# A change to a kernel

A Trainium2 kernel in raw Bass. Each change is traced through the code before it is run; then its result is given, and at the end why.

## The inputs

From the reference program:

~~~python
kernel_name = 'mk_adaln_ffn_d2_seqx_r8_ae1ce8'
~~~

The reference program's inputs, by name, type and shape:

~~~text
x: float32 [64, 32, 512]
cond_128: float32 [64, 128]
fside_S_0: float32 [32]
L0_cond_W0: float32 [128, 128]
L0_cond_b0: float32 [128]
L0_cond_W1: float32 [128, 128]
L0_cond_b1: float32 [128]
L0_cond_W2: float32 [128, 8]
L0_cond_b2: float32 [8]
L0_cond_weight: float32 [8, 32, 32, 1]
L0_cond_bias_k: float32 [8, 32]
L0_ffn_gate_q: int32 [1376, 512]
L0_ffn_gate_scale: float32 [1376]
L0_ffn_gate_A: float32 [512, 32]
L0_ffn_gate_B: float32 [32, 1376]
L0_ffn_up_q: int32 [1376, 512]
L0_ffn_up_scale: float32 [1376]
L0_ffn_up_A: float32 [512, 32]
L0_ffn_up_B: float32 [32, 1376]
L0_ffn_down_q: int32 [512, 1376]
L0_ffn_down_scale: float32 [512]
L0_ffn_down_A: float32 [1376, 32]
L0_ffn_down_B: float32 [32, 512]
L1_cond_weight: float32 [32, 8, 9]
L1_cond_c_weight: float32 [32, 128]
L1_ffn_weight: float32 [512, 512]
~~~

## The kernel

This version passes the check below. Parts that the changes do not touch are left out, as marked.

~~~python
from contextlib import ExitStack
import concourse.bass as bass
from concourse import mybir
F32 = mybir.dt.float32
F32R = mybir.dt.float32r
BF16 = mybir.dt.bfloat16
I32 = mybir.dt.int32
U16 = mybir.dt.uint16
ACT = mybir.ActivationFunctionType
ALU = mybir.AluOpType
AX_X = mybir.AxisListType.X
P = 128
B, S, H = 64, 32, 512
TOKENS = B * S
I = 1376
R = 32
EXPERTS = 8
TAPS, PAD = 9, 4
CONV_GROUPS = 4
Q_ZERO, Q_STEP, LR_SCALE = 7.5, 0.005, 0.02
FP8_MAX, AMAX_MIN = 448.0, 1e-12
HC = H // P
IC = -(-I // P)
GROUPS = TOKENS // P
GB = P // S
TILE = 512
TILES = TOKENS // TILE
TG = TILE // P
PAIRS = B // 2
CG = S // CONV_GROUPS
RING = 8
STACKED = 3
EXP_MASK = 0x7F80
E4M3_MIN_NORMAL = 2.0 ** -6
ROUND_AT_3_BITS = 1.5 * 2.0 ** 20
COND_WIDTHS = (B, P, P, EXPERTS, 1, 1, EXPERTS)
COND_AT = tuple(sum(COND_WIDTHS[:n]) for n in range(len(COND_WIDTHS)))
COND_COLS = sum(COND_WIDTHS)
OB = P // S
def width(ic):
    return min(P, I - ic * P)
def build(nc, x, cond_pack, cond_w, bias_k, gate_q, up_q, gate_s, up_s,
          lr_a, gate_b, up_b, down_q, down_s, down_a, down_b, conv_w, ctx_w, fside, ffn_w,
          block_mask, ident_in, sel_in, out):
    with ExitStack() as ctx:
        def sb(name, shape, dt, stack=ctx):
            return stack.enter_context(nc.sbuf_tensor(name, shape, dt))
        def sem(name):
            return ctx.enter_context(nc.semaphore(name))
        ps = ctx.enter_context(nc.psum_tensor("ps", [P, 8, 512], F32))
        x_nat = sb("x_nat", [P, GROUPS, H], F32)
        conv_wt = sb("conv_wt", [P, TAPS, P], F32R)
        ctx_bias = sb("ctx_bias", [P, PAIRS], F32)
        ident = sb("ident", [P, P], F32)
        ones = sb("ones", [P, P], F32)
        y_buf = sb("y_buf", [P, 2, H], F32)
        small = sb("small", [P, 64], F32)
        amax = sb("amax", [P, GROUPS + 2], F32)
        x1_hi = sb("x1_hi", [P, HC, TILE], F32R)
        x1_lo = sb("x1_lo", [P, HC, TILE], F32R)
        down_w = sb("down_w", [P, IC, H], F32R)
        gate_b4 = sb("gate_b4", [P, I], F32R)
        up_b4 = sb("up_b4", [P, I], F32R)
        down_b4 = sb("down_b4", [P, H], F32R)
# ... lines 65 to 113 left out
        phase2 = ExitStack()
        t_t = sb("t_t", [P, HC, TOKENS], F32, phase2)
        stacked = [sb(f"stacked{n}", [P, H + 2 * PAD], F32R, phase2) for n in range(STACKED)]
        conv_part = sb("conv_part", [64, 2, H], F32, phase2)
        z_buf = sb("z_buf", [P, 2, H], F32, phase2)
        ffn_f = sb("ffn_f", [P, HC * H], F32, phase2)
        ffn_q = sb("ffn_q", [P, HC * H], BF16, phase2)
        v16 = sb("v16", [P, 2, H], BF16, phase2)
        e16 = sb("e16", [P, 2, H], BF16, phase2)
        m16 = sb("m16", [P, 2, H], BF16, phase2)
        v_plus = sb("v_plus", [P, 2, H], F32, phase2)
        q_raw = sb("q_raw", [P, 2, H], BF16, phase2)
        q_fp8 = sb("q_fp8", [P, 2, H], BF16, phase2)
        o_buf = sb("o_buf", [P, 4, H], F32, phase2)
        phase2.close()
        cond_in = sem("cond_in")
        mixw_in = sem("mixw_in")
        x_in = [sem(f"x_in{t}") for t in range(TILES)]
        lr_in = sem("lr_in")
        lrb_in = sem("lrb_in")
        scale_in = sem("scale_in")
        down_in = sem("down_in")
        conv_in = sem("conv_in")
        q_in = [sem(f"q_in{n}") for n in range(RING)]
        ffn_in = sem("ffn_in")
        out_done = [sem(f"out_done{n}") for n in range(4)]
        const_set = sem("const_set")
        mix_zero = sem("mix_zero")
        h0_mm, h0_act = sem("h0_mm"), sem("h0_act")
        h1_mm, h1_act = sem("h1_mm"), sem("h1_act")
        logit_mm = sem("logit_mm")
        soft = sem("soft")
# ... lines 146 to 175 left out
        z_tr, tt_ready, amax_ready = sem("z_tr"), sem("tt_ready"), sem("amax_ready")
        wmax, wmax_tr, wsc_mm = sem("wmax"), sem("wmax_tr"), sem("wsc_mm")
        xmax, xmax_tr, xsc_mm = sem("xmax"), sem("xmax_tr"), sem("xsc_mm")
        scales_ready = sem("scales_ready")
        v_ready, exp_ready, m_ready = sem("v_ready"), sem("exp_ready"), sem("m_ready")
        wq_step = sem("wq_step")
        ffn_ready, v_plus_ready, q_raw_ready = sem("ffn_ready"), sem("v_plus_ready"), sem("q_raw_ready")
        q_fp8_ready = sem("q_fp8_ready")
        ffn_mm, o_ready = sem("ffn_mm"), sem("o_ready")
        slots = [("gate", ic) if m == 0 else ("up", ic) for ic in range(IC) for m in range(2)]
        slots += [("down", ic) for ic in range(IC)]
        def slot_width(n):
            kind, ic = slots[n]
            return H if kind == "down" else HC * width(ic)
        def slot(n):
            return x_nat[:, GROUPS - RING + n % RING, 0:slot_width(n)].bitcast(I32)
        def slot_dram(n):
            kind, ic = slots[n]
            a = {"gate": gate_q, "up": up_q, "down": down_q}[kind]
            return a[:, H * ic:H * ic + slot_width(n)]
        def slot_weights(n):
            kind, ic = slots[n]
            w = {"gate": gate_w[:], "up": up_w[:], "down": down_w[:].rearrange("p c n -> p (c n)")}[kind]
            return w[:, H * ic:H * ic + slot_width(n)]
        def bank(ic, n):
            return 4 * (ic % 2) + n
        split_buf = [a_buf[:, 1, :], b_buf[:, 1, :], a_buf[:, 0, :], b_buf[:, 0, :]]
        p_hi, p_lo = h_hi[:, IC - 2, :], h_lo[:, IC - 2, :]
        t4 = [h_hi[:, IC - 1, :], h_lo[:, IC - 1, :]]
        def plain(ap):
            return ap.bitcast(F32)
        def x_tile(dram, t):
            return dram[t * TILE:(t + 1) * TILE, :].rearrange("(g p) h -> p g h", p=P)
        def spread_mix(copy, q, args):
            for b in range(GB):
                src = ps[q * S:(q + 1) * S, 5, :].rearrange("p (o g b) -> p b g o", g=GROUPS, b=GB)[:, b]
                dst = mix[b * S:(b + 1) * S, :, b * S:(b + 1) * S].rearrange("p g (o q) -> p q g o", q=OB)[:, q]
                last = copy(dst, src, *args)
            return last
        block = ctx.enter_context(nc.Block())
        @block.sync
        def _(sp):
            sp.dma_start(cond_in_sb[:], cond_pack).then_inc(cond_in, 16)
            sp.dma_start(cond_w_sb[:].rearrange("k o p -> k (o p)"), cond_w).then_inc(mixw_in, 16)
            sp.dma_start(bias_k_sb[:], bias_k).then_inc(mixw_in, 16)
            sp.dma_start(ident[:], ident_in).then_inc(lr_in, 16)
            sp.dma_start(stage_sel[:].rearrange("p m q -> p (m q)"), sel_in).then_inc(lr_in, 16)
            sp.dma_start(stage_lr_a[:].rearrange("p c m r -> p (c m r)"), lr_a).then_inc(lr_in, 16)
            sp.dma_start(stage_gate_b[:], gate_b).then_inc(lrb_in, 16)
            sp.dma_start(stage_up_b[:], up_b).then_inc(lrb_in, 16)
            sp.dma_start(x_nat[:, 0:TG, :], x_tile(x, 0)).then_inc(x_in[0], 16)
            def load_slot(n):
                if n >= RING:
                    sp.wait_ge(q_ready, n - RING + 1)
                sp.dma_start(slot(n), slot_dram(n)).then_inc(q_in[n % RING], 16)
            for n in range(4):
                load_slot(n)
            sp.dma_start(gate_sc[:], gate_s).then_inc(scale_in, 16)
            sp.dma_start(up_sc[:], up_s).then_inc(scale_in, 16)
            for n in range(4, RING):
                load_slot(n)
            sp.dma_start(down_sb[:], down_s).then_inc(down_in, 16)
            sp.dma_start(stage_down_a[:].rearrange("p c r -> p (c r)"), down_a).then_inc(down_in, 16)
            sp.dma_start(stage_down_b[:], down_b).then_inc(down_in, 16)
            sp.dma_start(stage_conv[:].rearrange("p t o -> p (t o)"), conv_w).then_inc(conv_in, 16)
            sp.dma_start(stage_mask[:], block_mask).then_inc(conv_in, 16)
            sp.dma_start(stage_side[:], fside).then_inc(conv_in, 16)
            sp.dma_start(stage_ctx_w[:], ctx_w).then_inc(conv_in, 16)
            for n in range(RING, 2 * IC):
                load_slot(n)
            sp.dma_start(x_nat[:, TG:2 * TG, :], x_tile(x, 1)).then_inc(x_in[1], 16)
            for n in range(2 * IC, 3 * IC):
                load_slot(n)
            sp.wait_ge(q_ready, 3 * IC)
            for t in range(2, TILES):
                sp.dma_start(x_nat[:, t * TG:(t + 1) * TG, :], x_tile(x, t)).then_inc(x_in[t], 16)
            sp.wait_ge(down_mm, TILES * TG)
            sp.dma_start(ffn_f[:], ffn_w).then_inc(ffn_in, 16)
            for g in range(GROUPS):
                sp.wait_ge(o_ready, g + 1)
                sp.dma_start(out[g * P:(g + 1) * P, :], o_buf[:, g % 4, :]).then_inc(out_done[g % 4], 16)
            for n in range(4):
                sp.wait_ge(out_done[n], 16 * GROUPS // 4)
        @block.tensor
        def _(pe):
            mm = nc.tensor.matmul
            pe.wait_ge(cond_in, 16)
            mm(ps[:, 0, 0:B], w0_sb, cond_sb, start=True, stop=True).then_inc(h0_mm, 1)
            pe.wait_ge(h0_act, 1)
            mm(ps[:, 1, 0:B], w1_sb, h0[:], start=True, stop=True).then_inc(h1_mm, 1)
            pe.wait_ge(h1_act, 1)
            mm(ps[0:B, 2, 0:EXPERTS], h1[:], w2_sb, start=True, stop=True).then_inc(logit_mm, 1)
            pe.wait_ge(soft, 4)
            pe.wait_ge(lr_in, 3 * 16)
# ... lines 270 to 272 left out
            for o in range(S // OB):
                last = mm(ps[:, 5, o * B:(o + 1) * B], cond_w_sb[:, o, :], att_t[:], start=True, stop=True)
            last.then_inc(mix_mm, 1)
            def mixed_bias(t):
                mm(ps[:, 4 + t, :], ones[0:EXPERTS, :],
                   att_bias[:].rearrange("k b s -> k (b s)")[:, t * TILE:(t + 1) * TILE],
                   start=True, stop=True).then_inc(aggb_mm, 1)
            pe.wait_ge(const_set, 1)
            pe.wait_ge(att_ready, 2)
            mixed_bias(0)
            def condition(t):
                pe.wait_ge(x_in[t], 16)
                for c in range(HC):
                    for g in range(t * TG, (t + 1) * TG):
                        last = mm(ps[:, c, (g % TG) * P:(g % TG + 1) * P], x_nat[:, g, c * P:(c + 1) * P],
                                  mix[:, g, :], start=True, stop=True)
                    last.then_inc(cond_mm, 1)
                    yield
            def down_low_rank_turn(t, j):
                n = t * TG + j
                pe.wait_ge(rep_ready, n + 1)
                nc.tensor.transpose(ps[:, 6 + j % 2, P:2 * P], t_rep[:, j % 2].rearrange("p m r -> p (m r)"),
                                    ident[:]).then_inc(rep_tr, 1)
            def down_low_rank(t, j):
                n = t * TG + j
                pe.wait_ge(t4d_hi_ready, n + 1)
                pe.wait_ge(t4d_lo_ready, n + 1)
                mm(ps[:, 6 + j % 2, :], t4d[:, j % 2, :], down_b4[:], start=True, stop=True).then_inc(down_l_mm, 1)
# ... lines 301 to 324 left out
            def quantised(t, ic, m):
                if t == 0:
                    pe.wait_ge(q_ready, 2 * ic + m + 1)
                w = (gate_w, up_w)[m]
                k = width(ic)
                for c in range(HC):
                    for part in (x1_hi, x1_lo):
                        last = mm(ps[0:k, bank(ic, 2 * m), :], w[:, H * ic + c * k:H * ic + (c + 1) * k],
                                  part[:, c, :], start=c == 0 and part is x1_hi, stop=c == HC - 1 and part is x1_lo)
                last.then_inc(q_mm, 1)
            def low_rank(t, ic, m):
                w = (gate_b4, up_b4)[m]
                mm(ps[0:width(ic), bank(ic, 2 * m + 1), :], w[:, ic * P:ic * P + width(ic)], t4[m],
                   start=True, stop=True).then_inc(l_mm, 1)
# ... lines 339 to 400 left out
            def turn(g):
                pe.wait_ge(z_ready, 2 * g + 2)
                if g >= 2:
                    pe.wait_ge(tt_ready, g - 1)
                for c in range(HC):
                    last = nc.tensor.transpose(ps[:, 4 + g % 2, c * P:(c + 1) * P],
                                               z_buf[:, g % 2, c * P:(c + 1) * P], ident[:])
                last.then_inc(z_tr, 1)
            def spread_scale(maxima, tr_sem, row_sem, mm_sem, col, row):
                pe.wait_ge(maxima, 1)
                nc.tensor.transpose(ps[0:1, 6, 0:P], amax[:, col:col + 1], ident[:]).then_inc(tr_sem, 1)
                pe.wait_ge(row_sem, 5)
                mm(ps[:, 7, 0:2], ones[0:1, :], small[0:1, row:row + 2], start=True, stop=True).then_inc(mm_sem, 1)
            for p in range(PAIRS):
                pe.wait_ge(stack_hi_ready, p + 1)
# ... lines 416 to 418 left out
                for k in range(TAPS):
                    last = mm(ps[:, p % 4, :], conv_wt[:, k, :], stacked[p % STACKED][:, k:k + H],
                              start=k == 0, stop=k == TAPS - 1)
                last.then_inc(conv_mm, 1)
                if p == 0:
                    down_low_rank_turn(TILES - 1, TG - 1)
                if p == 1:
                    down_low_rank(TILES - 1, TG - 1)
                if p % 2 == 0 and p >= 2:
                    turn(p // 2 - 1)
                if p == 4:
                    spread_scale(wmax, wmax_tr, wmax, wsc_mm, GROUPS, 0)
            turn(GROUPS - 1)
            spread_scale(xmax, xmax_tr, xmax, xsc_mm, GROUPS + 1, 8)
            pe.wait_ge(ffn_ready, HC)
            for g in range(GROUPS):
                pe.wait_ge(q_fp8_ready, g + 1)
                if g >= 4:
                    pe.wait_ge(o_ready, g - 3)
                for c in range(HC):
                    last = mm(ps[:, g % 4, :], q_fp8[:, g % 2, c * P:(c + 1) * P], ffn_q[:, c * H:(c + 1) * H],
                              start=c == 0, stop=c == HC - 1)
                last.then_inc(ffn_mm, 1)
        @block.scalar
        def _(act):
            copy, activation = ACT.Copy, nc.scalar.activation
            act.wait_ge(cond_in, 16)
            act.wait_ge(h0_mm, 1)
            activation(h0[:], ps[:, 0, 0:B], ACT.Gelu, bias=b0_sb).then_inc(h0_act, 1)
            act.wait_ge(h1_mm, 1)
            activation(h1[:], ps[:, 1, 0:B], ACT.Gelu, bias=b1_sb).then_inc(h1_act, 1)
            act.wait_ge(soft, 2)
            activation(probs[:], logits[:], ACT.Exp, bias=stat[:, 0:1], accum_out=stat[:, 1:2]).then_inc(exp_done, 1)
            act.wait_ge(lr_in, 3 * 16)
            activation(sel[:], stage_sel[:], copy)
            activation(lr_a_w[:, :, :, 0, :], stage_lr_a[:], copy).then_inc(lra_hi, 1)
            act.wait_ge(mix_mm, 1)
            act.wait_ge(mix_zero, 1)
            for q in range(2, OB):
                last = spread_mix(activation, q, (copy,))
            last.then_inc(mix_ready, 1)
            def split_mixed(t):
                for c in range(HC):
                    act.wait_ge(xs_ready, t * HC + c + 1)
                    activation(x1_hi[:, c, :], split_buf[c], copy).then_inc(x1_hi_ready, 1)
            def keep_bias(t):
                act.wait_ge(aggb_mm, t + 1)
                activation(agg_b[:, t * TILE:(t + 1) * TILE], ps[:, 4 + t, :], copy).then_inc(aggb_ready, 1)
            keep_bias(0)
            act.wait_ge(lrb_in, 2 * 16)
            activation(gate_b4[:], stage_gate_b[:], copy).then_inc(lrb_hi, 1)
            activation(up_b4[:], stage_up_b[:], copy).then_inc(lrb_hi, 1)
            split_mixed(0)
            for t in range(1, TILES):
# ... lines 473 to 479 left out
            def down_part(t, j):
                act.wait_ge(down_mm, t * TG + j + 1)
                activation(t_part[:, j % 2, :], ps[:, 6 + j % 2, R:2 * R], copy,
                           scale=LR_SCALE).then_inc(part_ready, 1)
            def down_t4(t, j):
                act.wait_ge(rep_tr, t * TG + j + 1)
                activation(t4d[:, j % 2, :], ps[:, 6 + j % 2, P:2 * P], copy).then_inc(t4d_hi_ready, 1)
            def h_high(t, ic):
                n = t * IC + ic
                act.wait_ge(h_ready, n + 1)
                k = width(ic)
                activation(h_hi[0:k, ic, :], a_buf[0:k, ic % 2, :], copy).then_inc(h_hi_ready, 1)
            def stack_high(p):
                r0, g = 64 * (p % 2), p // 2
                act.wait_ge(x2_ready, g + 1)
                if p >= STACKED:
                    act.wait_ge(conv_mm, p - STACKED + 1)
                activation(stacked[p % STACKED][r0:r0 + 64, PAD:PAD + H], x_nat[r0:r0 + 64, g, :],
                           copy).then_inc(stack_hi_ready, 1)
            for t in range(TILES):
# ... lines 500 to 505 left out
                for ic in range(IC):
# ... lines 507 to 509 left out
                    if ic >= 2:
                        act.wait_ge(h_lo_ready, n - 1)
                    activation(a_buf[0:k, ic % 2, :], ps[0:k, bank(ic, 0), :], copy,
                               scale=gate_sc[0:k, ic:ic + 1]).then_inc(ag_ready, 1)
                    act.wait_ge(q_mm, 2 * n + 2)
                    activation(b_buf[0:k, ic % 2, :], ps[0:k, bank(ic, 2), :], copy,
                               scale=up_sc[0:k, ic:ic + 1]).then_inc(au_ready, 1)
                    if ic == 0:
                        for m in range(2):
                            act.wait_ge(sel_mm, 2 * t + m + 1)
                            activation(t4[m], ps[:, bank(1, 2 * m + 1), :], copy).then_inc(t4_hi_ready, 1)
                    if ic >= 1:
                        h_high(t, ic - 1)
                    act.wait_ge(g_ready, n + 1)
                    activation(a_buf[0:k, ic % 2, :], a_buf[0:k, ic % 2, :], ACT.Silu).then_inc(silu_ready, 1)
                h_high(t, IC - 1)
# ... lines 526 to 534 left out
            def keep_turned(g):
                act.wait_ge(z_tr, g + 1)
                activation(t_t[:, :, g * P:(g + 1) * P], ps[:, 4 + g % 2, :].rearrange("p (c q) -> p c q", c=HC),
                           copy).then_inc(tt_ready, 1)
            for p in range(PAIRS):
                if 1 <= p < PAIRS - STACKED + 1:
                    stack_high(p + STACKED - 1)
                if p == 1:
                    down_t4(TILES - 1, TG - 1)
                act.wait_ge(conv_mm, p + 1)
                if p >= 2:
                    act.wait_ge(z_ready, p - 1)
                activation(conv_part[:, p % 2, :], ps[64:P, p % 4, :], ACT.Identity,
                           bias=ctx_bias[64:P, p:p + 1]).then_inc(part_out, 1)
                if p % 2 == 1 and p >= 3:
                    keep_turned(p // 2 - 1)
            keep_turned(GROUPS - 1)
            act.wait_ge(scales_ready, 3)
            for g in range(GROUPS):
                if g >= 2:
                    act.wait_ge(exp_ready, g - 1)
                activation(v16[:, g % 2, :].rearrange("p (c q) -> p c q", c=HC), t_t[:, :, g * P:(g + 1) * P], copy,
                           scale=small[:, 16:17]).then_inc(v_ready, 1)
        @block.gpsimd
        def _(pool):
            nc.gpsimd.memset(mix[:], 0.0).then_inc(mix_zero, 1)
            for m, (w, st) in enumerate(((gate_b4, stage_gate_b), (up_b4, stage_up_b))):
                pool.wait_ge(lrb_hi, m + 1)
                for q in (1, 3):
                    rows = slice(q * S, (q + 1) * S)
                    last = nc.gpsimd.tensor_tensor(w[rows, :], st[rows, :], plain(w[rows, :]), ALU.subtract)
                last.then_inc(lrb_ready, 1)
            for t in range(TILES):
                for ic in range(IC):
                    n = t * IC + ic
                    k = width(ic)
                    pool.wait_ge(h_hi_ready, n + 1)
                    nc.gpsimd.tensor_tensor(h_lo[0:k, ic, :], a_buf[0:k, ic % 2, :], plain(h_hi[0:k, ic, :]),
                                            ALU.subtract).then_inc(h_lo_ready, 1)
                    if ic == 1 and t > 0:
                        n = t * TG - 1
                        pool.wait_ge(y_ready, n + 1)
                        nc.gpsimd.tensor_tensor(x_nat[:, n, :], y_buf[:, n % 2, :], x_nat[:, n, :],
                                                ALU.add).then_inc(x2_ready, 1)
                for j in range(TG - 1 if t + 1 < TILES else TG):
                    n = t * TG + j
                    pool.wait_ge(y_ready, n + 1)
                    nc.gpsimd.tensor_tensor(x_nat[:, n, :], y_buf[:, j % 2, :], x_nat[:, n, :],
                                            ALU.add).then_inc(x2_ready, 1)
            for g in range(GROUPS):
                pool.wait_ge(v_plus_ready, g + 1)
                if g >= 2:
                    pool.wait_ge(q_fp8_ready, g - 1)
                nc.gpsimd.tensor_tensor(q_raw[:, g % 2, :], v_plus[:, g % 2, :], m16[:, g % 2, :],
                                        ALU.subtract).then_inc(q_raw_ready, 1)
        @block.vector
        def _(dve):
            v = nc.vector
            v.memset(ones[:], 1.0).then_inc(const_set, 1)
            dve.wait_ge(cond_in, 16)
            dve.wait_ge(logit_mm, 1)
            v.tensor_tensor(logits[:], ps[0:B, 2, 0:EXPERTS], b2_sb, ALU.add).then_inc(soft, 1)
            dve.wait_ge(soft, 1)
            v.tensor_reduce(stat[:, 0:1], logits[:], AX_X, ALU.max, negate=True).then_inc(soft, 1)
            dve.wait_ge(exp_done, 1)
            v.reciprocal(stat[:, 2:3], stat[:, 1:2]).then_inc(soft, 1)
            dve.wait_ge(soft, 3)
            v.tensor_scalar(att[:], probs[:], stat[:, 2:3], None, ALU.mult).then_inc(soft, 1)
            dve.wait_ge(att_tr, 1)
            v.tensor_copy(att_t[:], ps[0:EXPERTS, 3, 0:B]).then_inc(att_ready, 1)
            dve.wait_ge(att_ready, 1)
            dve.wait_ge(mixw_in, 2 * 16)
            def expert_bias(b0, b1):
                v.tensor_tensor(att_bias[:, b0:b1], att_t[:, b0:b1].unsqueeze(2).to_broadcast([EXPERTS, b1 - b0, S]),
                                bias_k_sb[:].unsqueeze(1).to_broadcast([EXPERTS, b1 - b0, S]),
                                ALU.mult).then_inc(att_ready, 1)
            expert_bias(0, TILE // S)
            dve.wait_ge(mix_mm, 1)
            dve.wait_ge(mix_zero, 1)
            for q in range(2):
                last = spread_mix(v.tensor_copy, q, ())
            last.then_inc(mix_ready, 1)
            expert_bias(TILE // S, B)
            def convert(n):
                dve.wait_ge(q_in[n % RING], 16 * (n // RING + 1))
                v.tensor_scalar(slot_weights(n), slot(n), Q_ZERO, None, ALU.subtract).then_inc(q_ready, 1)
            def split_mixed(t):
                for c in range(HC):
                    dve.wait_ge(cond_mm, t * HC + c + 1)
                    v.tensor_tensor(split_buf[c], ps[:, c, :], agg_b[:, t * TILE:(t + 1) * TILE],
                                    ALU.add).then_inc(xs_ready, 1)
                    if c > 0:
                        split_low(t, c - 1)
                split_low(t, HC - 1)
            def split_low(t, c):
                dve.wait_ge(x1_hi_ready, t * HC + c + 1)
                v.tensor_tensor(x1_lo[:, c, :], split_buf[c], plain(x1_hi[:, c, :]),
                                ALU.subtract).then_inc(x1_lo_ready, 1)
# ... lines 633 to 662 left out
            def down_rep(t, j):
                n = t * TG + j
                dve.wait_ge(part_ready, n + 1)
                v.scalar_tensor_tensor(t_rep[:, j % 2], ps[:, 6 + j % 2, 0:R].unsqueeze(1).to_broadcast([P, 4, R]),
                                       LR_SCALE, t_part[:, j % 2].unsqueeze(1).to_broadcast([P, 4, R]),
                                       ALU.mult, ALU.add).then_inc(rep_ready, 1)
            def down_scaled(t, j):
                n = t * TG + j
                if n >= 2:
                    dve.wait_ge(x2_ready, n - 1)
                v.tensor_tensor(y_buf[:, j % 2, :], ps[:, 4 + j % 2, :], down_sb[:], ALU.mult).then_inc(yq_ready, 1)
            def down_t4(t, j):
                dve.wait_ge(t4d_hi_ready, t * TG + j + 1)
                v.tensor_tensor(t4d[64:P, j % 2, :], ps[64:P, 6 + j % 2, P:2 * P], plain(t4d[64:P, j % 2, :]),
                                ALU.subtract).then_inc(t4d_lo_ready, 1)
            def down_sum(t, j):
                n = t * TG + j
                dve.wait_ge(down_l_mm, n + 1)
                dve.wait_ge(yq_ready, n + 1)
                v.tensor_tensor(y_buf[:, j % 2, :], ps[:, 6 + j % 2, :], y_buf[:, j % 2, :],
                                ALU.add).then_inc(y_ready, 1)
            def stack_low(p):
                r0, g = 64 * (p % 2), p // 2
                dve.wait_ge(stack_hi_ready, p + 1)
                s = stacked[p % STACKED]
                v.tensor_tensor(s[64 - r0:P - r0, PAD:PAD + H], x_nat[r0:r0 + 64, g, :],
                                plain(s[r0:r0 + 64, PAD:PAD + H]), ALU.subtract).then_inc(stack_lo_ready, 1)
            for t in range(TILES):
# ... lines 691 to 701 left out
                for ic in range(IC):
# ... lines 703 to 715 left out
                    dve.wait_ge(l_mm, 2 * n + 2)
                    v.tensor_tensor(b, ps[0:k, bank(ic, 3), :], b, ALU.add).then_inc(u_ready, 1)
                    dve.wait_ge(silu_ready, n + 1)
                    dve.wait_ge(u_ready, n + 1)
                    v.tensor_tensor(a, a, b, ALU.mult).then_inc(h_ready, 1)
                if t == 0:
                    for later in range(2 * IC + 4, 3 * IC):
# ... lines 723 to 737 left out
            def scale_from(maxima, tr_sem, row):
                dve.wait_ge(tr_sem, 1)
                largest = small[0:1, row + 2:row + 3]
                v.tensor_reduce(largest, ps[0:1, 6, 0:P], AX_X, ALU.max).then_inc(maxima, 1)
                dve.wait_ge(maxima, 2)
                v.tensor_scalar(largest, largest, AMAX_MIN, None, ALU.max).then_inc(maxima, 1)
                dve.wait_ge(maxima, 3)
                v.reciprocal(small[0:1, row:row + 1], largest).then_inc(maxima, 1)
                v.tensor_scalar(small[0:1, row + 1:row + 2], largest, 1.0 / FP8_MAX, None,
                                ALU.mult).then_inc(maxima, 1)
            weight_steps = [0]
            def step(ins):
                ins.then_inc(wq_step, 1)
                weight_steps[0] += 1
                dve.wait_ge(wq_step, weight_steps[0])
            for p in range(PAIRS):
                if 1 <= p < PAIRS - STACKED + 1:
                    stack_low(p + STACKED - 1)
                if p == 1:
                    down_t4(TILES - 1, TG - 1)
                r0, g = 64 * (p % 2), p // 2
                dve.wait_ge(part_out, p + 1)
                if g >= 2 and p % 2 == 0:
                    dve.wait_ge(z_tr, g - 1)
                v.tensor_tensor(z_buf[r0:r0 + 64, g % 2, :], ps[0:64, p % 4, :], conv_part[:, p % 2, :],
                                ALU.add).then_inc(z_ready, 1)
                if p == 1:
                    down_sum(TILES - 1, TG - 1)
                if p % 2 == 1:
                    dve.wait_ge(z_ready, p + 1)
                    v.tensor_reduce(amax[:, g:g + 1], z_buf[:, g % 2, :], AX_X, ALU.max,
                                    apply_absolute_value=True).then_inc(amax_ready, 1)
                if p == 2:
                    dve.wait_ge(ffn_in, 16)
                    v.tensor_reduce(amax[:, GROUPS:GROUPS + 1], ffn_f[:], AX_X, ALU.max,
                                    apply_absolute_value=True).then_inc(wmax, 1)
                if p == 4:
                    scale_from(wmax, wmax_tr, 0)
                if p == 6:
                    dve.wait_ge(wsc_mm, 1)
                    v.tensor_scalar(small[:, 18:19], ps[:, 7, 0:1], FP8_MAX, None, ALU.mult).then_inc(scales_ready, 1)
                    v.tensor_copy(small[:, 19:20], ps[:, 7, 1:2]).then_inc(scales_ready, 1)
                    dve.wait_ge(scales_ready, 2)
                if 8 <= p < 8 + 2 * HC and p % 2 == 0:
                    c = (p - 8) // 2
                    w = ffn_f[:, c * H:(c + 1) * H]
                    step(v.tensor_scalar(v16[:, 0, :], w, small[:, 18:19], None, ALU.mult))
                    step(v.tensor_scalar(e16[:, 0, :].bitcast(U16), v16[:, 0, :].bitcast(U16), EXP_MASK, None,
                                         ALU.bitwise_and))
                    step(v.tensor_scalar(m16[:, 0, :], e16[:, 0, :], E4M3_MIN_NORMAL, ROUND_AT_3_BITS,
                                         ALU.max, ALU.mult))
                    step(v.scalar_tensor_tensor(v_plus[:, 0, :], w, small[:, 18:19], m16[:, 0, :],
                                                ALU.mult, ALU.add))
                    step(v.tensor_tensor(q_raw[:, 0, :], v_plus[:, 0, :], m16[:, 0, :], ALU.subtract))
                    v.tensor_scalar(ffn_q[:, c * H:(c + 1) * H], q_raw[:, 0, :], FP8_MAX, -FP8_MAX,
                                    ALU.min, ALU.max).then_inc(ffn_ready, 1)
            dve.wait_ge(amax_ready, GROUPS)
            v.tensor_reduce(amax[:, GROUPS + 1:GROUPS + 2], amax[:, 0:GROUPS], AX_X, ALU.max).then_inc(xmax, 1)
            scale_from(xmax, xmax_tr, 8)
            dve.wait_ge(xsc_mm, 1)
            v.tensor_scalar(small[:, 16:17], ps[:, 7, 0:1], FP8_MAX, None, ALU.mult).then_inc(scales_ready, 1)
            v.tensor_scalar(small[:, 17:18], ps[:, 7, 1:2], small[:, 19:20], None, ALU.mult).then_inc(scales_ready, 1)
            dve.wait_ge(scales_ready, 4)
            def clip(g):
                dve.wait_ge(q_raw_ready, g + 1)
                if g >= 2:
                    dve.wait_ge(ffn_mm, g - 1)
                v.tensor_scalar(q_fp8[:, g % 2, :], q_raw[:, g % 2, :], FP8_MAX, -FP8_MAX,
                                ALU.min, ALU.max).then_inc(q_fp8_ready, 1)
            def output(g):
                dve.wait_ge(ffn_mm, g + 1)
                if g >= 4:
                    dve.wait_ge(out_done[g % 4], 16 * (g // 4))
                v.scalar_tensor_tensor(o_buf[:, g % 4, :], ps[:, g % 4, :], small[:, 17:18], x_nat[:, g, :],
                                       ALU.mult, ALU.add).then_inc(o_ready, 1)
            for g in range(GROUPS):
                e, m = e16[:, g % 2, :], m16[:, g % 2, :]
                dve.wait_ge(v_ready, g + 1)
                v.tensor_scalar(e.bitcast(U16), v16[:, g % 2, :].bitcast(U16), EXP_MASK, None,
                                ALU.bitwise_and).then_inc(exp_ready, 1)
                if g >= 2:
                    dve.wait_ge(q_raw_ready, g - 1)
                dve.wait_ge(exp_ready, g + 1)
                v.tensor_scalar(m, e, E4M3_MIN_NORMAL, ROUND_AT_3_BITS, ALU.max, ALU.mult).then_inc(m_ready, 1)
                dve.wait_ge(m_ready, g + 1)
                v.scalar_tensor_tensor(v_plus[:, g % 2, :].rearrange("p (c q) -> p c q", c=HC),
                                       t_t[:, :, g * P:(g + 1) * P], small[:, 16:17],
                                       m.rearrange("p (c q) -> p c q", c=HC), ALU.mult,
                                       ALU.add).then_inc(v_plus_ready, 1)
                if g >= 1:
                    clip(g - 1)
                if g >= 2:
                    output(g - 2)
            clip(GROUPS - 1)
            output(GROUPS - 2)
            output(GROUPS - 1)
def kernel(x, cond_128, fside_S_0, L0_cond_W0, L0_cond_b0, L0_cond_W1, L0_cond_b1, L0_cond_W2, L0_cond_b2,
           L0_cond_weight, L0_cond_bias_k, L0_ffn_gate_q, L0_ffn_gate_scale, L0_ffn_gate_A, L0_ffn_gate_B,
           L0_ffn_up_q, L0_ffn_up_scale, L0_ffn_up_A, L0_ffn_up_B, L0_ffn_down_q, L0_ffn_down_scale,
           L0_ffn_down_A, L0_ffn_down_B, L1_cond_weight, L1_cond_c_weight, L1_ffn_weight):
    import numpy as np
    import concourse.bacc as bacc
    from concourse.bass_utils import run_bass_kernel_spmd
    a = np.asarray
    def chunked(w):
        w = a(w).T.reshape(HC, P, I)
        return np.concatenate([w[:, :, ic * P:ic * P + width(ic)].transpose(1, 0, 2).reshape(P, -1)
                               for ic in range(IC)], axis=1)
    def by_chunk(w):
        w = a(w)
        w = np.concatenate([w, np.zeros((IC * P - I,) + w.shape[1:], w.dtype)])
        return w.reshape(IC, P, -1).transpose(1, 0, 2).reshape(P, -1)
    def broadcast(w, n):
        return np.broadcast_to(a(w)[None, :], (n, len(w)))
    lr_a = np.stack([a(L0_ffn_gate_A), a(L0_ffn_up_A)], axis=1).reshape(HC, P, 2 * R).transpose(1, 0, 2)
    cond_pack = np.zeros((P, COND_COLS), np.float32)
    for at, w in zip(COND_AT, (a(cond_128).T, a(L0_cond_W0), a(L0_cond_W1), a(L0_cond_W2), a(L0_cond_b0)[:, None],
                               a(L0_cond_b1)[:, None], broadcast(L0_cond_b2, B))):
        cond_pack[:w.shape[0], at:at + w.shape[1]] = w
    conv_w = a(L1_cond_weight).reshape(CONV_GROUPS, CG, CG, TAPS).transpose(0, 2, 3, 1).reshape(S, TAPS * CG)
    row, col = np.arange(P)[:, None], np.arange(2 * CONV_GROUPS)[None, :]
    block_mask = ((row // S % 2 == col // CONV_GROUPS) & (row % S // CG == col % CONV_GROUPS)).astype(np.float32)
    row, col = np.arange(P)[:, None], np.arange(2 * P)[None, :]
    sel = ((row % R == col % R) & (row // (2 * R) == col // P)).astype(np.float32)
    arrays = {
        "x": a(x).reshape(TOKENS, H), "cond_pack": cond_pack,
        "cond_w": a(L0_cond_weight).reshape(EXPERTS, S * S), "bias_k": a(L0_cond_bias_k),
        "gate_q": chunked(L0_ffn_gate_q), "up_q": chunked(L0_ffn_up_q),
        "gate_s": by_chunk(L0_ffn_gate_scale), "up_s": by_chunk(L0_ffn_up_scale),
        "lr_a": lr_a.reshape(P, -1), "gate_b": np.tile(a(L0_ffn_gate_B), (4, 1)),
        "up_b": np.tile(a(L0_ffn_up_B), (4, 1)),
        "down_q": by_chunk(a(L0_ffn_down_q).T), "down_s": broadcast(L0_ffn_down_scale, P),
        "down_a": by_chunk(L0_ffn_down_A), "down_b": np.tile(a(L0_ffn_down_B), (4, 1)),
        "conv_w": np.tile(conv_w, (4, 1)), "ctx_w": a(L1_cond_c_weight).T,
        "fside": np.tile(a(fside_S_0), 4)[:, None],
        "ffn_w": a(L1_ffn_weight).reshape(HC, P, H).transpose(1, 0, 2).reshape(P, -1),
        "block_mask": block_mask, "ident": np.eye(P, dtype=np.float32), "sel": sel,
    }
    arrays = {f"in_{k}": np.ascontiguousarray(v) for k, v in arrays.items()}
    nc = bacc.Bacc("TRN2", target_bir_lowering=False, num_devices=1, dynamic_dma_scratch_size=1024)
    aps = [nc.dram_tensor(k, v.shape, mybir.dt.from_np(v.dtype), kind="ExternalInput").ap()
           for k, v in arrays.items()]
    out = nc.dram_tensor("out", (TOKENS, H), F32, kind="ExternalOutput").ap()
    build(nc, *aps, out)
    r = run_bass_kernel_spmd(nc, [arrays], core_ids=[0])
    return r.results[0]["out"].reshape(B, S, H)
~~~

## The check

Each version is built for the chip and then run in the instruction-level simulator with its race detector on. The run must end, and the outputs must be finite and agree with the reference within bounds. A version can fail by a data race, a semaphore race, a deadlock, NaN or inf, wrong values, a read of memory that it has not written, or a refusal by the build. The simulator fills memory that was never written with NaN and refuses most reads of bytes that still belong to an earlier tile.

## Change 1, to the kernel above

~~~diff
--- before.py
+++ after.py
@@ -28,8 +28,11 @@
 TG = TILE // P
 PAIRS = B // 2
 CG = S // CONV_GROUPS
+STEPS = (1,) + (2,) * (GROUPS // 2 - 1) + (1,)
 RING = 8
 STACKED = 3
+WMAX = GROUPS + 2
+W_STEPS, W_FIRST = 6, 8
 EXP_MASK = 0x7F80
 E4M3_MIN_NORMAL = 2.0 ** -6
 ROUND_AT_3_BITS = 1.5 * 2.0 ** 20
@@ -55,7 +58,7 @@
         ones = sb("ones", [P, P], F32)
         y_buf = sb("y_buf", [P, 2, H], F32)
         small = sb("small", [P, 64], F32)
-        amax = sb("amax", [P, GROUPS + 2], F32)
+        amax = sb("amax", [P, WMAX + HC], F32)
         x1_hi = sb("x1_hi", [P, HC, TILE], F32R)
         x1_lo = sb("x1_lo", [P, HC, TILE], F32R)
         down_w = sb("down_w", [P, IC, H], F32R)
@@ -118,13 +121,12 @@
         z_buf = sb("z_buf", [P, 2, H], F32, phase2)
         ffn_f = sb("ffn_f", [P, HC * H], F32, phase2)
         ffn_q = sb("ffn_q", [P, HC * H], BF16, phase2)
-        v16 = sb("v16", [P, 2, H], BF16, phase2)
-        e16 = sb("e16", [P, 2, H], BF16, phase2)
-        m16 = sb("m16", [P, 2, H], BF16, phase2)
-        v_plus = sb("v_plus", [P, 2, H], F32, phase2)
-        q_raw = sb("q_raw", [P, 2, H], BF16, phase2)
-        q_fp8 = sb("q_fp8", [P, 2, H], BF16, phase2)
-        o_buf = sb("o_buf", [P, 4, H], F32, phase2)
+        v16 = sb("v16", [P, 2, 2 * H], BF16, phase2)
+        m16 = sb("m16", [P, 2, 2 * H], BF16, phase2)
+        v_plus = sb("v_plus", [P, 2, 2 * H], F32, phase2)
+        q_raw = sb("q_raw", [P, 2, 2 * H], BF16, phase2)
+        q_fp8 = sb("q_fp8", [P, 2, 2 * H], BF16, phase2)
+        o_buf = sb("o_buf", [P, 2, 2 * H], F32, phase2)
         phase2.close()
         cond_in = sem("cond_in")
         mixw_in = sem("mixw_in")
@@ -136,7 +138,7 @@
         conv_in = sem("conv_in")
         q_in = [sem(f"q_in{n}") for n in range(RING)]
         ffn_in = sem("ffn_in")
-        out_done = [sem(f"out_done{n}") for n in range(4)]
+        out_done = [sem(f"out_done{n}") for n in range(2)]
         const_set = sem("const_set")
         mix_zero = sem("mix_zero")
         h0_mm, h0_act = sem("h0_mm"), sem("h0_act")
@@ -179,7 +181,8 @@
         scales_ready = sem("scales_ready")
         v_ready, exp_ready, m_ready = sem("v_ready"), sem("exp_ready"), sem("m_ready")
         wq_step = sem("wq_step")
-        ffn_ready, v_plus_ready, q_raw_ready = sem("ffn_ready"), sem("v_plus_ready"), sem("q_raw_ready")
+        wmax_part = sem("wmax_part")
+        v_plus_ready, q_raw_ready = sem("v_plus_ready"), sem("q_raw_ready")
         q_fp8_ready = sem("q_fp8_ready")
         ffn_mm, o_ready = sem("ffn_mm"), sem("o_ready")
         slots = [("gate", ic) if m == 0 else ("up", ic) for ic in range(IC) for m in range(2)]
@@ -202,6 +205,9 @@
         split_buf = [a_buf[:, 1, :], b_buf[:, 1, :], a_buf[:, 0, :], b_buf[:, 0, :]]
         p_hi, p_lo = h_hi[:, IC - 2, :], h_lo[:, IC - 2, :]
         t4 = [h_hi[:, IC - 1, :], h_lo[:, IC - 1, :]]
+        steps = [(sum(STEPS[:n]), k) for n, k in enumerate(STEPS)]
+        def by_chunk(ap, k):
+            return ap[:, 0:k * H].rearrange("p (c q) -> p c q", c=HC)
         def plain(ap):
             return ap.bitcast(F32)
         def x_tile(dram, t):
@@ -251,11 +257,12 @@
                 sp.dma_start(x_nat[:, t * TG:(t + 1) * TG, :], x_tile(x, t)).then_inc(x_in[t], 16)
             sp.wait_ge(down_mm, TILES * TG)
             sp.dma_start(ffn_f[:], ffn_w).then_inc(ffn_in, 16)
-            for g in range(GROUPS):
-                sp.wait_ge(o_ready, g + 1)
-                sp.dma_start(out[g * P:(g + 1) * P, :], o_buf[:, g % 4, :]).then_inc(out_done[g % 4], 16)
-            for n in range(4):
-                sp.wait_ge(out_done[n], 16 * GROUPS // 4)
+            for n, (g, k) in enumerate(steps):
+                sp.wait_ge(o_ready, n + 1)
+                sp.dma_start(out[g * P:(g + k) * P, :].rearrange("(k p) h -> p k h", p=P),
+                             o_buf[:, n % 2, 0:k * H].rearrange("p (k h) -> p k h", k=k)).then_inc(out_done[n % 2], 16)
+            for n in range(2):
+                sp.wait_ge(out_done[n], 16 * len(range(n, len(steps), 2)))
         @block.tensor
         def _(pe):
             mm = nc.tensor.matmul
@@ -426,18 +433,19 @@
                     down_low_rank(TILES - 1, TG - 1)
                 if p % 2 == 0 and p >= 2:
                     turn(p // 2 - 1)
-                if p == 4:
+                if p == 7:
                     spread_scale(wmax, wmax_tr, wmax, wsc_mm, GROUPS, 0)
             turn(GROUPS - 1)
             spread_scale(xmax, xmax_tr, xmax, xsc_mm, GROUPS + 1, 8)
-            pe.wait_ge(ffn_ready, HC)
-            for g in range(GROUPS):
-                pe.wait_ge(q_fp8_ready, g + 1)
-                if g >= 4:
-                    pe.wait_ge(o_ready, g - 3)
-                for c in range(HC):
-                    last = mm(ps[:, g % 4, :], q_fp8[:, g % 2, c * P:(c + 1) * P], ffn_q[:, c * H:(c + 1) * H],
-                              start=c == 0, stop=c == HC - 1)
+            pe.wait_ge(wq_step, W_STEPS * HC)
+            for n, (g, k) in enumerate(steps):
+                pe.wait_ge(q_fp8_ready, n + 1)
+                if n >= 2:
+                    pe.wait_ge(o_ready, n - 1)
+                for j in range(k):
+                    for c in range(HC):
+                        last = mm(ps[:, 2 * (n % 2) + j, :], by_chunk(q_fp8[:, n % 2], k)[:, c, j * P:(j + 1) * P],
+                                  ffn_q[:, c * H:(c + 1) * H], start=c == 0, stop=c == HC - 1)
                 last.then_inc(ffn_mm, 1)
         @block.scalar
         def _(act):
@@ -539,7 +547,7 @@
             for p in range(PAIRS):
                 if 1 <= p < PAIRS - STACKED + 1:
                     stack_high(p + STACKED - 1)
-                if p == 1:
+                if p == 0:
                     down_t4(TILES - 1, TG - 1)
                 act.wait_ge(conv_mm, p + 1)
                 if p >= 2:
@@ -550,10 +558,10 @@
                     keep_turned(p // 2 - 1)
             keep_turned(GROUPS - 1)
             act.wait_ge(scales_ready, 3)
-            for g in range(GROUPS):
-                if g >= 2:
-                    act.wait_ge(exp_ready, g - 1)
-                activation(v16[:, g % 2, :].rearrange("p (c q) -> p c q", c=HC), t_t[:, :, g * P:(g + 1) * P], copy,
+            for n, (g, k) in enumerate(steps):
+                if n >= 2:
+                    act.wait_ge(m_ready, n - 1)
+                activation(by_chunk(v16[:, n % 2], k), t_t[:, :, g * P:(g + k) * P], copy,
                            scale=small[:, 16:17]).then_inc(v_ready, 1)
         @block.gpsimd
         def _(pool):
@@ -581,11 +589,13 @@
                     pool.wait_ge(y_ready, n + 1)
                     nc.gpsimd.tensor_tensor(x_nat[:, n, :], y_buf[:, j % 2, :], x_nat[:, n, :],
                                             ALU.add).then_inc(x2_ready, 1)
-            for g in range(GROUPS):
-                pool.wait_ge(v_plus_ready, g + 1)
-                if g >= 2:
-                    pool.wait_ge(q_fp8_ready, g - 1)
-                nc.gpsimd.tensor_tensor(q_raw[:, g % 2, :], v_plus[:, g % 2, :], m16[:, g % 2, :],
+            for n, (g, k) in enumerate(steps):
+                if k == 1:
+                    continue
+                pool.wait_ge(v_plus_ready, n + 1)
+                if n >= 2:
+                    pool.wait_ge(q_fp8_ready, n - 1)
+                nc.gpsimd.tensor_tensor(q_raw[:, n % 2, 0:k * H], v_plus[:, n % 2, 0:k * H], m16[:, n % 2, 0:k * H],
                                         ALU.subtract).then_inc(q_raw_ready, 1)
         @block.vector
         def _(dve):
@@ -745,15 +755,23 @@
                 v.reciprocal(small[0:1, row:row + 1], largest).then_inc(maxima, 1)
                 v.tensor_scalar(small[0:1, row + 1:row + 2], largest, 1.0 / FP8_MAX, None,
                                 ALU.mult).then_inc(maxima, 1)
-            weight_steps = [0]
-            def step(ins):
-                ins.then_inc(wq_step, 1)
-                weight_steps[0] += 1
-                dve.wait_ge(wq_step, weight_steps[0])
+            def round_weight(n):
+                c = n // W_STEPS
+                w, scale = ffn_f[:, c * H:(c + 1) * H], small[:, 18:19]
+                v, m, plus, q = (t[:, 0, 0:H] for t in (v16, m16, v_plus, q_raw))
+                if n > 0:
+                    dve.wait_ge(wq_step, n)
+                (lambda: nc.vector.tensor_scalar(v, w, scale, None, ALU.mult),
+                 lambda: nc.vector.tensor_scalar(v.bitcast(U16), v.bitcast(U16), EXP_MASK, None, ALU.bitwise_and),
+                 lambda: nc.vector.tensor_scalar(m, v, E4M3_MIN_NORMAL, ROUND_AT_3_BITS, ALU.max, ALU.mult),
+                 lambda: nc.vector.scalar_tensor_tensor(plus, w, scale, m, ALU.mult, ALU.add),
+                 lambda: nc.vector.tensor_tensor(q, plus, m, ALU.subtract),
+                 lambda: nc.vector.tensor_scalar(ffn_q[:, c * H:(c + 1) * H], q, FP8_MAX, -FP8_MAX, ALU.min,
+                                                 ALU.max))[n % W_STEPS]().then_inc(wq_step, 1)
             for p in range(PAIRS):
                 if 1 <= p < PAIRS - STACKED + 1:
                     stack_low(p + STACKED - 1)
-                if p == 1:
+                if p == 0:
                     down_t4(TILES - 1, TG - 1)
                 r0, g = 64 * (p % 2), p // 2
                 dve.wait_ge(part_out, p + 1)
@@ -767,30 +785,24 @@
                     dve.wait_ge(z_ready, p + 1)
                     v.tensor_reduce(amax[:, g:g + 1], z_buf[:, g % 2, :], AX_X, ALU.max,
                                     apply_absolute_value=True).then_inc(amax_ready, 1)
-                if p == 2:
+                if 2 <= p < 2 + HC:
                     dve.wait_ge(ffn_in, 16)
-                    v.tensor_reduce(amax[:, GROUPS:GROUPS + 1], ffn_f[:], AX_X, ALU.max,
-                                    apply_absolute_value=True).then_inc(wmax, 1)
-                if p == 4:
+                    c = p - 2
+                    v.tensor_reduce(amax[:, WMAX + c:WMAX + c + 1], ffn_f[:, c * H:(c + 1) * H], AX_X, ALU.max,
+                                    apply_absolute_value=True).then_inc(wmax_part, 1)
+                if p == 2 + HC:
+                    dve.wait_ge(wmax_part, HC)
+                    v.tensor_reduce(amax[:, GROUPS:GROUPS + 1], amax[:, WMAX:WMAX + HC], AX_X,
+                                    ALU.max).then_inc(wmax, 1)
+                if p == 7:
                     scale_from(wmax, wmax_tr, 0)
-                if p == 6:
+                if p == 8:
                     dve.wait_ge(wsc_mm, 1)
                     v.tensor_scalar(small[:, 18:19], ps[:, 7, 0:1], FP8_MAX, None, ALU.mult).then_inc(scales_ready, 1)
                     v.tensor_copy(small[:, 19:20], ps[:, 7, 1:2]).then_inc(scales_ready, 1)
                     dve.wait_ge(scales_ready, 2)
-                if 8 <= p < 8 + 2 * HC and p % 2 == 0:
-                    c = (p - 8) // 2
-                    w = ffn_f[:, c * H:(c + 1) * H]
-                    step(v.tensor_scalar(v16[:, 0, :], w, small[:, 18:19], None, ALU.mult))
-                    step(v.tensor_scalar(e16[:, 0, :].bitcast(U16), v16[:, 0, :].bitcast(U16), EXP_MASK, None,
-                                         ALU.bitwise_and))
-                    step(v.tensor_scalar(m16[:, 0, :], e16[:, 0, :], E4M3_MIN_NORMAL, ROUND_AT_3_BITS,
-                                         ALU.max, ALU.mult))
-                    step(v.scalar_tensor_tensor(v_plus[:, 0, :], w, small[:, 18:19], m16[:, 0, :],
-                                                ALU.mult, ALU.add))
-                    step(v.tensor_tensor(q_raw[:, 0, :], v_plus[:, 0, :], m16[:, 0, :], ALU.subtract))
-                    v.tensor_scalar(ffn_q[:, c * H:(c + 1) * H], q_raw[:, 0, :], FP8_MAX, -FP8_MAX,
-                                    ALU.min, ALU.max).then_inc(ffn_ready, 1)
+                if W_FIRST <= p < W_FIRST + W_STEPS * HC:
+                    round_weight(p - W_FIRST)
             dve.wait_ge(amax_ready, GROUPS)
             v.tensor_reduce(amax[:, GROUPS + 1:GROUPS + 2], amax[:, 0:GROUPS], AX_X, ALU.max).then_inc(xmax, 1)
             scale_from(xmax, xmax_tr, 8)
@@ -798,39 +810,47 @@
             v.tensor_scalar(small[:, 16:17], ps[:, 7, 0:1], FP8_MAX, None, ALU.mult).then_inc(scales_ready, 1)
             v.tensor_scalar(small[:, 17:18], ps[:, 7, 1:2], small[:, 19:20], None, ALU.mult).then_inc(scales_ready, 1)
             dve.wait_ge(scales_ready, 4)
-            def clip(g):
-                dve.wait_ge(q_raw_ready, g + 1)
-                if g >= 2:
-                    dve.wait_ge(ffn_mm, g - 1)
-                v.tensor_scalar(q_fp8[:, g % 2, :], q_raw[:, g % 2, :], FP8_MAX, -FP8_MAX,
+            def subtract(n, k):
+                dve.wait_ge(v_plus_ready, n + 1)
+                v.tensor_tensor(q_raw[:, n % 2, 0:k * H], v_plus[:, n % 2, 0:k * H], m16[:, n % 2, 0:k * H],
+                                ALU.subtract).then_inc(q_raw_ready, 1)
+            def clip(n, k):
+                dve.wait_ge(q_raw_ready, n + 1)
+                if n >= 2:
+                    dve.wait_ge(ffn_mm, n - 1)
+                v.tensor_scalar(q_fp8[:, n % 2, 0:k * H], q_raw[:, n % 2, 0:k * H], FP8_MAX, -FP8_MAX,
                                 ALU.min, ALU.max).then_inc(q_fp8_ready, 1)
-            def output(g):
-                dve.wait_ge(ffn_mm, g + 1)
-                if g >= 4:
-                    dve.wait_ge(out_done[g % 4], 16 * (g // 4))
-                v.scalar_tensor_tensor(o_buf[:, g % 4, :], ps[:, g % 4, :], small[:, 17:18], x_nat[:, g, :],
+            def output(n, g, k):
+                dve.wait_ge(ffn_mm, n + 1)
+                if n >= 2:
+                    dve.wait_ge(out_done[n % 2], 16 * (n // 2))
+                banks = ps[:, 2 * (n % 2):2 * (n % 2) + k, :].rearrange("p k h -> p (k h)")
+                v.scalar_tensor_tensor(o_buf[:, n % 2, 0:k * H], banks, small[:, 17:18],
+                                       x_nat[:, g:g + k, :].rearrange("p k h -> p (k h)"),
                                        ALU.mult, ALU.add).then_inc(o_ready, 1)
-            for g in range(GROUPS):
-                e, m = e16[:, g % 2, :], m16[:, g % 2, :]
-                dve.wait_ge(v_ready, g + 1)
-                v.tensor_scalar(e.bitcast(U16), v16[:, g % 2, :].bitcast(U16), EXP_MASK, None,
-                                ALU.bitwise_and).then_inc(exp_ready, 1)
-                if g >= 2:
-                    dve.wait_ge(q_raw_ready, g - 1)
-                dve.wait_ge(exp_ready, g + 1)
+            for n, (g, k) in enumerate(steps):
+                e, m = v16[:, n % 2, 0:k * H], m16[:, n % 2, 0:k * H]
+                dve.wait_ge(v_ready, n + 1)
+                v.tensor_scalar(e.bitcast(U16), e.bitcast(U16), EXP_MASK, None, ALU.bitwise_and).then_inc(exp_ready, 1)
+                if n >= 2:
+                    dve.wait_ge(q_raw_ready, n - 1)
+                dve.wait_ge(exp_ready, n + 1)
                 v.tensor_scalar(m, e, E4M3_MIN_NORMAL, ROUND_AT_3_BITS, ALU.max, ALU.mult).then_inc(m_ready, 1)
-                dve.wait_ge(m_ready, g + 1)
-                v.scalar_tensor_tensor(v_plus[:, g % 2, :].rearrange("p (c q) -> p c q", c=HC),
-                                       t_t[:, :, g * P:(g + 1) * P], small[:, 16:17],
-                                       m.rearrange("p (c q) -> p c q", c=HC), ALU.mult,
-                                       ALU.add).then_inc(v_plus_ready, 1)
-                if g >= 1:
-                    clip(g - 1)
-                if g >= 2:
-                    output(g - 2)
-            clip(GROUPS - 1)
-            output(GROUPS - 2)
-            output(GROUPS - 1)
+                dve.wait_ge(m_ready, n + 1)
+                v.scalar_tensor_tensor(by_chunk(v_plus[:, n % 2], k), t_t[:, :, g * P:(g + k) * P], small[:, 16:17],
+                                       by_chunk(m16[:, n % 2], k), ALU.mult, ALU.add).then_inc(v_plus_ready, 1)
+                if k == 1:
+                    subtract(n, k)
+                    if n == 0:
+                        clip(n, k)
+                if n >= 2:
+                    clip(n - 1, steps[n - 1][1])
+                if n >= 2:
+                    output(n - 2, *steps[n - 2])
+            n = len(steps) - 1
+            clip(n, steps[n][1])
+            output(n - 1, *steps[n - 1])
+            output(n, *steps[n])
 def kernel(x, cond_128, fside_S_0, L0_cond_W0, L0_cond_b0, L0_cond_W1, L0_cond_b1, L0_cond_W2, L0_cond_b2,
            L0_cond_weight, L0_cond_bias_k, L0_ffn_gate_q, L0_ffn_gate_scale, L0_ffn_gate_A, L0_ffn_gate_B,
            L0_ffn_up_q, L0_ffn_up_scale, L0_ffn_up_A, L0_ffn_up_B, L0_ffn_down_q, L0_ffn_down_scale,
~~~

### Trace

1. Hunks in order.
 - Constants: `STEPS` (1, seven 2s, 1), `WMAX` = 18, `W_STEPS, W_FIRST = 6, 8`.
 - `amax` grows from 18 to 22 columns.
 - `e16` goes. `v16`, `m16`, `v_plus`, `q_raw` and `q_fp8` double. `o_buf` becomes [P, 2, 2H].
 - `out_done` has two semaphores. `ffn_ready` goes and `wmax_part` comes.
 - `steps` and a local `by_chunk` are added.
 - SP: output DMAs go per step, n%2.
 - PE: `spread_scale(wmax...)` moves to p == 7. The final loop goes per step, on banks 2*(n%2)+j.
 - ACT: `down_t4` moves to p == 0. `v16` is written per step, gated by `m_ready`.
 - Pool: subtracts only where k == 2.
 - DVE: `round_weight`, one operation per p. `down_t4` at p == 0. Weight maximum in four parts. `subtract`, `clip` and `output` per step.

2. Step table. 1+7*2+1 = 16 = GROUPS. `steps` is (0,1), (1,2), (3,2), ... (13,2), (15,1), nine entries, n = 0..8. Every group is covered once.

3. Space. The old final-phase buffers take 2048*4 + 4096 + 2048 + 8192 = 22528 B. The new ones take 4096*4 + 8192 + 8192 = 32768 B, which is 10240 B more. Phase 2 then comes to 32768 + 6240 + 4096 + 4096 + 8192 + 4096 + 32768 = 92256 B. It overlays earlier tensors whose declarations are left out, so the total cannot be formed. The buffers up to `ffn_q` keep their offsets. The moved ones are first written at p = 8 or later, after DVE's `part_out` waits have passed eight convolutions.

4. `down_t4` at p == 0: can ACT block PE? ACT waits for `rep_tr` 16. PE sends it after conv 0, in `down_low_rank_turn(TILES - 1, TG - 1)`. Conv 0 came before any progress of the ACT and DVE loops in the old version too, since their first waits were `conv_mm` 1 and `part_out` 1. No `down_rep` or `down_part` stands in those loops, so `rep_ready` 16 comes from before them. DVE then waits for `t4d_hi_ready` 16, which ACT gives at p = 0 before it needs DVE. PE overwrites bank 7 at p == 1 only after `t4d_lo_ready` 16. The `t4d` slot was last read by the matmul of n = 13, issued before the transpose; the Trainium skill's TensorE page has MATMULs completing in program order. The move holds.

5. Weight maximum. p = 2..5 write columns 18..21, with `wmax_part` reaching 4. At p = 6, `dve.wait_ge(wmax_part, HC)` precedes the reduce into column 16, which sets `wmax` to 1. At p = 7 PE finishes conv 7, waits for `wmax` 1, transposes into bank 6 and waits for `wmax` 5. DVE at p = 7 needs `part_out` 8, which needs conv 7, already issued, and `z_ready` 6, given at p = 5; then `scale_from` supplies 2..5. At p = 8 DVE waits for `wsc_mm` 1, issued at PE's p = 7, and for `z_tr` 3, which came from `turn(2)` at PE's p = 6. No cycle.

6. `round_weight`. n = p - 8 runs 0..23 and PAIRS = 32, so all 24 run. At p = 8 `small[:, 18:19]` is written and `scales_ready` 2 awaited before operation 0. Each later n waits for `wq_step` n. Chunk c = 1 starts at n = 6 and rewrites v16[:, 0] after step 5 completes. The local `v` shadows the engine alias, but the lambdas name `nc.vector`. The in-place mask covers the identical range, so every element keeps its place. PE waits for `wq_step` 24 before reading `ffn_q`. The removed `ffn_ready` wait is thereby replaced.

7. Layout. `by_chunk(v16[:, n % 2], k)` is [P, 4, k*128], the shape of t_t[:, :, g*P:(g+k)*P]. PE picks chunk c, columns j*128 to (j+1)*128, so group g+j lands in bank 2*(n%2)+j. `output` reads k contiguous banks against x_nat[:, g:g+k], k*512 elements each. The Trainium skill's advanced details page allows one instruction to read several PSUM banks on TRN2. A matmul still writes 512 columns in one bank.

8. Slot reuse.
 - ACT at n = 2 waits for `m_ready` 1, so v16[:, 0] has been consumed.
 - PE at n = 2 waits for `o_ready` 1, so banks 0 and 1 are free. At n = 8 it waits for 7, meaning step 6 was output.
 - `clip(2)` waits for `ffn_mm` 1.
 - `output(2)` waits for `out_done[0]` 16, `output(8)` for 64.
 - SP ends on 80 and 64, matching five and four DMAs.
 - The middle trip n = 4 writes `m` after `q_raw_ready` 3, so step 2 has been subtracted.

9. `q_raw_ready` now has two incrementing engines: DVE for n = 0 and 8, Pool for n = 1..7. Can their increments swap? At the start, `subtract(0)` increments and `clip(0)` waits for 1, all before v_plus(1) is issued. Pool's step 1 needs `v_plus_ready` 2, so 1 always comes before Pool's first. That end is ordered.

10. The other end. At n = 7 DVE issues v_plus(7), raising `v_plus_ready` to 8 and releasing Pool step 7. It then runs `clip(6)`, which waits for `q_raw_ready` 7 (DVE's step 0 and Pool's 1..6), and `output(5)`. At n = 8 it waits for `v_ready` 9, for `q_raw_ready` n-1 = 7, for `exp_ready` 9 and for `m_ready` 9. It issues v_plus(8), and `subtract(8, 1)` waits only for `v_plus_ready` 9. None of these waits covers Pool step 7.

11. So with the semaphore at 7, Pool's step 7 and DVE's `subtract(8, 1)` each add 1 in either order. Next comes `clip(7, 2)`: `dve.wait_ge(q_raw_ready, n + 1)` is a wait for 8. It is meant for Pool's step 7 but DVE's own step 8 increment can meet it. `clip(7)` would then read q_raw[:, 1, 0:1024] while Pool may still be writing it. Could another wait close this? `ffn_mm` 6 in `clip(7)` concerns step 5. Pool's `q_fp8_ready` 6 gates Pool's start, not its end. Nothing closes it.

12. Does timing hide it? Pool handles 1024 elements with two inputs, while DVE has `clip(6)`, `output(5)` and the step 8 chain ahead. Pool may well finish first, leaving finite, correct values. The ambiguity of the wait for 8 remains whatever the timing, and the race detector is on.

13. Weighing. No hang, illegal operand or unwritten read was found on the printed lines. The fault is the wait for `q_raw_ready` 8, which unordered Pool and DVE increments can meet. The overlapping access to q_raw[:, 1] follows only through that wait, so a semaphore race ranks above a plain data race. The forecast is that the check stops on the semaphore race at `q_raw_ready`.

Verdict before the run: it fails with a semaphore race (chance of passing: 7 in 100).

### Result

The version failed with a semaphore race.

~~~text
SemaphoreRace: DVE (I-4642) waits for semaphore $201 q_raw_ready >= 8, which can be met by Pool (I-3541) (incremented it to 8) and also by DVE (I-4640) (incremented it to 9): on hardware the wait may pass after either.
~~~

## Trying a fix

Step 11 found this fault. The wait for 8, I-4642, is in `clip(7, 2)`. Pool's I-3541 is step 7, the intended increment. DVE's I-4640 is `subtract(8, 1)`, whose increment no wait places after Pool's, so it needs a wait for 8 before it.

~~~diff
--- before.py
+++ after.py
@@ -812,4 +812,6 @@
             dve.wait_ge(scales_ready, 4)
             def subtract(n, k):
+                if n > 0:
+                    dve.wait_ge(q_raw_ready, n)
                 dve.wait_ge(v_plus_ready, n + 1)
                 v.tensor_tensor(q_raw[:, n % 2, 0:k * H], v_plus[:, n % 2, 0:k * H], m16[:, n % 2, 0:k * H],
~~~

At n = 8 DVE now waits for 8 before its own increment, so only Pool's step 7 can supply 8. The later waits for 8 and 9 are then unambiguous. Pool step 7 needs `v_plus_ready` 8 and `q_fp8_ready` 6, both issued earlier by DVE, so no cycle arises. Step 0 is untouched and no count or space changes. The remaining risk is a hidden fault or a left-out line. Chance of passing: 90 in 100.

The patched version passed the check.

The run confirms that, with `dve.wait_ge(q_raw_ready, n)` before the subtraction of step 8, the check passes and no second fault shows; the patched version was not run on a chip. The patch cures the fault. It gives up the overlap of `subtract(8, 1)` with Pool's step 7, just before `clip(7, 2)`, which needs that step anyway. A semaphore of DVE's own for its subtractions would be another mend.

## Why change 1 failed

A wait for a count must not be open to an increment that is ordered neither after the wait nor after the increments it is meant to count; the message applies this rule to `q_raw_ready`. Before the change Pool alone incremented that semaphore, one step after another. The Trainium skill's overview has engines synchronise only through semaphores, so on a chip `clip(7)` could read `q_raw` before Pool finishes. Whether timing would expose it is not run.

The trace in hindsight. Steps 9 to 11 decided it, and they hold: step 9 showed the start ordered by `clip(0)`, step 10 that nothing at n = 8 covers Pool step 7, and step 11 named the wait. One count is off: step 3 has "have passed eight convolutions"; at p = 8 the wait is `part_out` 9, so nine, and its conclusion stands. Step 3 also has the buffers up to `ffn_q` "keep their offsets". That is shown only relative to one another: `amax`, declared before them, grows by 16 B, and the printed lines do not show whether that shifts them all. Step 12's guess that Pool may finish first fits the increment to 8. The patched version passed with the space, `down_t4`, weight and layout changes kept, which settles those doubts for the check. Steps 3 and 4 rested partly on left-out declarations and waits.

To carry over. When a change moves some trips of a loop to another engine but keeps one counting semaphore, check at each handover that the new engine's increment cannot stand in for one still pending on the old engine, at the last trips as well as the first.
